# A change to a kernel

A Trainium2 kernel in raw Bass. Each change is traced through the code before it is run; then its result is given, and at the end why.

## The inputs

From the reference program:

~~~python
kernel_name = 'mk_conv_seq_d2_conv_nhwc384_r4_8acd6d'
~~~

The reference program's inputs, by name, type and shape:

~~~text
x: float32 [16, 16, 16, 96]
L0_conv_n1_g: float32 [96]
L0_conv_n1_b: float32 [96]
L0_conv_w_in: float32 [96, 192]
L0_conv_b_in: float32 [192]
L0_conv_k_conv: float32 [3, 3, 1, 192]
L0_conv_on_g: float32 [192]
L0_conv_on_b: float32 [192]
L0_conv_w_out: float32 [192, 96]
L0_conv_b_out: float32 [96]
L0_conv_n2_g: float32 [96]
L0_conv_n2_b: float32 [96]
L0_conv_w1: float32 [96, 384]
L0_conv_b1: float32 [384]
L0_conv_w2: float32 [384, 96]
L0_conv_b2: float32 [96]
L1_conv_norm1_scale: float32 [96]
L1_conv_norm1_bias: float32 [96]
L1_conv_Wu: float32 [96, 96]
L1_conv_bu: float32 [96]
L1_conv_Wg: float32 [96, 96]
L1_conv_bg: float32 [96]
L1_conv_A: float32 [96, 96]
L1_conv_norm2_scale: float32 [96]
L1_conv_norm2_bias: float32 [96]
L1_conv_mlp_w1: float32 [96, 384]
L1_conv_mlp_b1: float32 [384]
L1_conv_mlp_w2: float32 [384, 96]
L1_conv_mlp_b2: float32 [96]
~~~

## The kernel

This version passes the check below. Parts that the changes do not touch are left out, as marked.

~~~python
from contextlib import ExitStack
import concourse.bass as bass
from concourse import mybir
F32 = mybir.dt.float32
F32R = mybir.dt.float32r
ALU = mybir.AluOpType
ACT = mybir.ActivationFunctionType
IMAGES, SIDE, D = 16, 16, 96
INNER, HIDDEN, STEPS = 2 * D, 4 * D, 8
DECAY, GAIN = 0.6, 0.4
P = 128
TOKENS = SIDE * SIDE
TILES = IMAGES // 2
TILE = 2 * TOKENS
CHUNKS = TILE // P
HB = INNER - P
HJ = HIDDEN // P
ROW = SIDE + 2
IMG = (SIDE + 1) * ROW
BANK = 512
AT_A = BANK - IMG
AT_B = ROW + 2
TAPS = [(dy, dx) for dy in (-1, 0, 1) for dx in (-1, 0, 1)]
EPS0, EPS1 = 1e-5, 1e-6
QS = 2 * STEPS - 1
# ... lines 26 to 32 stand in the diff
WO_COPIES = 5
L1_COPIES = 8
# ... lines 35 to 42 left out
def tile_known(t):
    return not isinstance(t, int) or 0 <= t < TILES
def peeled(i, k):
    return isinstance(i, int) and i == k
def is_last(t):
    return peeled(t, TILES - 1)
def wait(engine, sem, count):
    if not isinstance(count, int) or count > 0:
        engine.wait_ge(sem, count)
def build(nc, x, cols_d, rows_d, w0_d, w1_d, mix_d, ident_d, out):
    x_d = x.rearrange("(t i p) f -> t p i f", i=2, p=P)
    out_d = out.rearrange("(t i p) f -> t p i f", i=2, p=P)
    with ExitStack() as ctx:
        def sb(name, cols, dt=F32, rows=P):
            return ctx.enter_context(nc.sbuf_tensor(name, [rows, cols], dt))
# ... lines 58 to 61 left out
        bank = {b: ctx.enter_context(nc.psum_tensor(f"bank{b}", [P, 512], F32)) for b in (0, 1, 4, 5)}
        bank[2], bank[3] = pA[:, 0:BANK], pA[:, BANK:2 * BANK]
        bank[6], bank[7] = pM[:, 0:BANK], pM[:, BANK:2 * BANK]
        pB = bank[1]
        cols = sb("cols", len(COLS))
        rows = sb("rows", 3 * D)
# ... lines 68 to 70 left out
        ident = sb("ident", P)
# ... lines 72 to 77 left out
        wi_h, w1_h, m1_h, ug_h = (sb(n, c, F32R) for n, c in (
            ("wi_h", 384), ("w1_h", 384), ("m1_h", 384), ("ug_h", 2 * D)))
        wi_l, w1_l, m1_l, ug_l = (sb(n, c, F32R) for n, c in (
# ... lines 81 to 91 left out
            return cols[0:n, k:k + 1]
        x_all = sb("x_all", TILES * CHUNKS * D)
# ... lines 94 to 100 stand in the diff
        xc1, xc2 = (sb(f"xc{k}", TILE) for k in (1, 2))
        xh1, xh2, xh3, xh4 = (sb(f"xh{k}", TILE, F32R) for k in (1, 2, 3, 4))
        xl1, xl2, xl3, xl4 = (sb(f"xl{k}", TILE, F32R) for k in (1, 2, 3, 4))
# ... lines 104 to 107 left out
        mcA, mcB = sb("mcA", TILE), sb("mcB", TOKENS)
        xb, x2 = sb("xb", CHUNKS * D), sb("x2", CHUNKS * D)
        xr = sb("xr", CHUNKS * D)
        hid = sb("hid", HJ * TILE)
# ... lines 112 to 118 stand in the diff
            "w1_loaded", "ones_set", "pads_zero", "x_rows_set", "p_zero", "lhs_ready", "lhs_psum", "wi_ready",
            "onb_ready", "wo_psum", "wo_copied", "wo_ready", "brow_ready", "w1_high", "w1_low",
            "x_ones", "trx_first", "p_first_psum", "tap0_first", "conv_first",
            "lhs1_ready", "diag_act", "diag_dve", "diag_pool", "first_b_psum", "first_b_ready", "l1_psum", "l1_copied", "prep_high", "prep_low",
            "x_even_loaded", "x_odd_loaded", "bn1_step", "var1_ready", "ln1_step", "xn1_ready", "trx_done", "x1_split", "x1_lo",
            "p_psum", "tap0_done", "conv_step", "cT_done", "local_ready", "mix_done", "mixed_ready",
# ... lines 125 to 130 stand in the diff
            "hid1_psum", "gelu1_done", "m2_done", "y_ready", "y_stored")}
        block = ctx.enter_context(nc.Block())
        def x_tile(t):
            return x_all[:, bass.ts(t, CHUNKS * D)]
# ... lines 135 to 155 left out
        def ln2_bank(t):
            return bank[1 if is_last(t) else 6]
        def ln3_bank(t):
            return bank[1 if peeled(t, 0) else T_BANK]
# ... lines 160 to 174 stand in the diff
            return rec((0, 0, 1, 0, 1, 0, 1)[k], h)
# ... lines 176 to 199 left out
        def _(sp):
# ... lines 201 to 205 left out
            sp.dma_start(w0[0:D, 0:3 * P], w0_d[0:D, 0:3 * P]).then_inc(s["w_in_loaded"], 16)
            load_x(1)
            sp.wait_ge(*x_landed(1))
            sp.dma_start(w0[:, 3 * P:W0_EARLY], w0_d[:, 3 * P:W0_EARLY]).then_inc(s["w0_loaded"], 16)
            sp.dma_start(w0[:, W0_EARLY:], w0_d[:, W0_EARLY:]).then_inc(s["w0_rest_loaded"], 16)
            sp.dma_start(mix[:, :].rearrange("p (k n) -> p k n", k=2),
                         mix_d.rearrange("(k p) n -> p k n", p=P)).then_inc(s["mix_loaded"], 16)
            sp.dma_start(rows[:, :], rows_d.broadcast_to([P, 3 * D])).then_inc(s["rows_loaded"], 16)
            load_x(2)
# ... lines 215 to 223 stand in the diff
            sp.wait_ge(s["y_stored"], 16 * (TILES + 1))
        @block.gpsimd
        def _(pool):
# ... lines 227 to 241 left out
            def inverse_std(rs, var, step):
                pool.tensor_tensor(rs[:, :], var[:, :], power[:, :], ALU.pow).then_inc(step, 1)
# ... lines 244 to 249 left out
            def add_row(res, v, row, ready):
                pool.tensor_tensor(res.rearrange("p (k c) -> p k c", c=D),
                                   v.rearrange("p (k c) -> p k c", c=D),
                                   row.unsqueeze(1).broadcast_to([P, CHUNKS, D]), ALU.add).then_inc(ready, 1)
# ... lines 254 to 337 left out
                        pool.tensor_tensor(x_tile(e), xr[:, :], x_tile(e), ALU.add).then_inc(s["x3_ready"], 1)
# ... lines 339 to 346 left out
                    setup_w_out()
# ... lines 348 to 355 stand in the diff
                    wait(pool, s["hs_step"], 2 * c + k // 2)
                    pool.tensor_tensor(hs[c % 2][0:D, :], hs[c % 2][0:D, :], moved(c, k)[0:D, :], ALU.add)\
                        .then_inc(s["hs_step"], 1)
            def head(i):
                if i == TILES - 2:
                    ln3_std(0)
                if i == TILES - 1:
                    ln3_std(1)
            def turn():
                add_q(0, 1)
# ... lines 366 to 384 stand in the diff
            act.dma_start(cols[:, :], cols_d).then_inc(s["cols_loaded"], 16)
            act.dma_start(ident[:, :], ident_d).then_inc(s["ident_loaded"], 16)
            def split_high(xc, xh, src, done):
                act.activation(xc, src, ACT.Copy).then_inc(done, 1)
                act.activation(xh, src, ACT.Copy).then_inc(done, 1)
# ... lines 390 to 442 left out
            def setup_m1_high():
                act.activation(m1_h[0:D, :], m1_f[0:D, :], ACT.Copy).then_inc(s["prep_high"], 1)
            def gelu0(g, banks, parts=range(HJ)):
                if 0 in parts:
                    wait(act, s["w2_done"], g)
                for j in parts:
                    act.wait_ge(s["hid_psum"], 3 * g + j + 1)
                    act.activation(hid[:, j * TILE:(j + 1) * TILE], bank[banks[j]][:, :], ACT.Gelu,
# ... lines 451 to 460 stand in the diff
                act.wait_ge(s["ln1_step"], n + 1)
                act.wait_ge(*x_landed(n))
                wait(act, s["trx_done"], n)
                xt = x_tile(n)
                for k in range(2 if peeled(n, 0) else CHUNKS):
                    act.activation(xn1[:, k * D:(k + 1) * D], xt[:, k * D:(k + 1) * D], ACT.Copy,
                                   scale=rs1[:, k:k + 1]).then_inc(s["xn1_ready"], 1)
# ... lines 468 to 577 left out
            def evac_gu(c):
                if tile_known(c):
                    g_bank, u_bank = gu_bank(c)
                    act.wait_ge(s["gu_psum"], 2 * c + 1)
                    wait(act, s["q_ready"], QS * (c - 1))
                    act.activation(th[c % 2][0:D, :], bank[g_bank][0:D, :], ACT.Tanh, bias=B["g_half"][0:D],
                                   scale=0.5).then_inc(s["gu_ready"], 1)
                    act.wait_ge(s["gu_psum"], 2 * c + 2)
                    act.activation(nu[c % 2][0:D, :], bank[u_bank][0:D, :], ACT.Identity,
                                   bias=B["u_neg_half"][0:D], scale=-0.5).then_inc(s["gu_ready"], 1)
            def scale_rows(xn, v, rs, ready, which=range(CHUNKS)):
                for k in which:
                    act.activation(xn[:, k * D:(k + 1) * D], v[:, k * D:(k + 1) * D], ACT.Copy,
                                   scale=rs[:, k:k + 1]).then_inc(ready, 1)
            def normalize3(f):
# ... lines 593 to 609 stand in the diff
                    if peeled(c, 1):
                        gelu0(TILES - 1, M1_BANK, (j,))
                        if j == HJ - 1:
                            act.preload_act_table(ACT.Gelu_apprx_tanh)
                    if tile_known(g):
                        if j == 0:
                            wait(act, s["m2_done"], g)
# ... lines 617 to 641 stand in the diff
                           ones[D:D + 1, :].unsqueeze(1).broadcast_to([1, CHUNKS, P]), ACT.Copy)\
# ... lines 643 to 645 left out
        def _(dve):
            def pairs(v):
                return [v[:, 2 * a * D:2 * (a + 1) * D].rearrange("p (j c) -> p c j", j=2) for a in range(2)]
            def stats(st, var, sources, width, eps, step, ready, t, between=lambda a: None):
                for a, v in enumerate(sources):
                    dve.bn_stats(st[:, 6 * a:6 * a + 6], v).then_inc(step, 1)
                between(0)
                dve.wait_ge(step, 2 * t + 2)
                between(1)
                dve.tensor_scalar(var[:, :], st[:, 2:12:3], 1.0 / width, eps, ALU.mult, ALU.add).then_inc(ready, 1)
# ... lines 656 to 679 left out
            def first_tap(h, k, ready, count, done):
                acc, src = first_views(k, h)
                dve.wait_ge(s[ready], count)
                dve.scalar_tensor_tensor(out=acc, in0=src, scalar=col(f"kA{k}"), in1=acc,
                                         op0=ALU.mult, op1=ALU.add).then_inc(s[done], 1)
            def residual3(e, psum):
                dve.wait_ge(s["x2b_ready"], e + 1)
# ... lines 687 to 696 stand in the diff
                    wait(dve, s["gu_psum"], 2 * f)
                    dve.tensor_tensor(xl3[0:D, :], ln3_bank(f)[0:D, :], xh3[0:D, :].bitcast(F32), ALU.subtract)\
# ... lines 699 to 705 stand in the diff
                wait(dve, s["hid1_psum"], 3 * m)
                for h in range(2):
# ... lines 708 to 719 stand in the diff
                if i == TILES - 1:
                    ln3_stats(1)
            def body0(i):
# ... lines 723 to 790 left out
                if tile_known(m):
# ... lines 792 to 796 left out
                    for k in range(CHUNKS):
                        at = 2 * (k % 2) + k // 2
# ... lines 799 to 804 left out
            def step(c, k, halves=(0, 1)):
                if tile_known(c):
                    if k in (0, 2) and 0 in halves:
                        wait(dve, s["hs_step"], 2 * c - 1 + k // 2)
                    for h in halves:
                        dve.wait_ge(s["step_done"], HALF_STEPS * c + 2 * k + h + 1)
                        dve.scalar_tensor_tensor(out=moved(c, k + 1)[0:D, half(h)], in0=th[c % 2][0:D, half(h)],
                                                 scalar=1.0, in1=step_bank(k, h), op0=ALU.add, op1=ALU.mult)\
                           .then_inc(s["q_ready"], 1)
            def first_h(c):
                dve.wait_ge(s["gu_ready"], 2 * c + 2)
                wait(dve, s["h8_ready"], 2 * (c - 1))
                dve.scalar_tensor_tensor(out=hs[c % 2][0:D, :], in0=th[c % 2][0:D, :], scalar=-1.0,
                                         in1=nu[c % 2][0:D, :], op0=ALU.add, op1=ALU.mult).then_inc(s["q_ready"], 1)
            def last_h(c):
                wait(dve, s["trh_done"], c)
                dve.wait_ge(s["hs_step"], 2 * c + 2)
                for h in range(2):
                    dve.wait_ge(s["q_ready"], QS * c + QS - 1 + h)
                    dve.tensor_tensor(h8[0:D, half(h)], hs[c % 2][0:D, half(h)], q[c % 2][0:D, half(h)], ALU.add)\
                       .then_inc(s["h8_ready"], 1)
            def turn():
                for k in range(4):
# ... lines 828 to 841 stand in the diff
                    wait(dve, s["ln4_step"], m)
                    for h in range(2):
                        dve.wait_ge(s["trh_done"], m + 1 + h)
                        dve.tensor_tensor(x4[:, chunks(h)], last_bank(h)[:, 0:2 * D], x_tile(m)[:, chunks(h)], ALU.add)\
                           .then_inc(s["x4_ready"], 1)
                        dve.wait_ge(s["x4_ready"], m + 1 + h)
                        dve.bn_stats(st4[:, 6 * h:6 * h + 6], pairs(x4)[h]).then_inc(s["bn4_step"], 1)
# ... lines 849 to 891 stand in the diff
            run(dve, body0, body1, turn, head)
        @block.tensor
        def _(pe):
            def wc0(name, lo=0, hi=None, n=P):
                a, b = W0[name]
                return w0[0:n, a + lo:b if hi is None else a + hi]
            def wc1(name, lo=0, hi=None, n=P):
                a, b = W1[name]
                return w1[0:n, a + lo:b if hi is None else a + hi]
            def setup_w_in():
# ... lines 902 to 904 left out
                pe.matmul(bank[5][0:D + 1, 0:P], lhs_bA[:, :], ident[:, :], start=False, stop=True,
                          skip_group_check=True)
                pe.matmul(bank[5][0:D + 1, P:P + HB], lhs_bB[0:HB, :], ident[0:HB, 0:HB], start=False, stop=True,
                          skip_group_check=True)
# ... lines 909 to 950 left out
            def setup2():
                pe.matmul(bank[7][0:D, 0:384], lhs_m1[0:D, :], wc1("m1", n=D), start=True, stop=True)\
                  .then_inc(s["l1_psum"], 1)
            def transposes(dst, src, done, parts=range(CHUNKS)):
                for k in parts:
# ... lines 956 to 966 stand in the diff
                return pe.matmul(dst, wl, xh, start=False, stop=last)
            def mlp1(g, j, psum):
                if j == 0:
                    pe.wait_ge(s["x2_split"], 2 * g + 2)
                    wait(pe, s["gelu_done"], 3 * g)
# ... lines 972 to 978 left out
            def mlp2(e, j, psum, parts=range(CHUNKS)):
                if 0 in parts:
                    pe.wait_ge(s["gelu_done"], 3 * e + max(j + 1, 2))
                for k in parts:
                    last = pe.matmul(psum[:, k * D:(k + 1) * D],
                                     hid[:, j * TILE + k * P:j * TILE + (k + 1) * P],
                                     wc0("w2", j * D, (j + 1) * D), start=(j == 0 and k == 0),
                                     stop=(j == HJ - 1), skip_group_check=True)
                if j == HJ - 1 and CHUNKS - 1 in parts:
                    last.then_inc(s["w2_done"], 1)
            def ln3_transposes(f, parts=range(CHUNKS)):
                if 0 in parts:
                    pe.wait_ge(s["xn3_ready"], 4 * f + 4)
                    if peeled(f, 0):
                        pe.wait_ge(s["conv_step"], conv_count(TILES - 1, 8, 1))
                    elif peeled(f, 1):
                        pe.wait_ge(s["gelu_done"], 3 * (TILES - 2) + 1)
                    else:
                        wait(pe, s["x4_ready"], f - 1)
                transposes(ln3_bank(f), xn3, s["tr3_done"], parts)
            def gu(f, k):
# ... lines 1000 to 1008 left out
            def ln2_transposes(g, parts=range(CHUNKS)):
                if 0 in parts:
# ... lines 1011 to 1014 left out
                    elif not is_last(g):
                        pe.wait_ge(s["gelu_done"], 3 * g)
                transposes(ln2_bank(g), xn2, s["tr2_done"], parts)
            def rec_step(c, k, halves=(0, 1)):
                if tile_known(c):
                    if peeled(c, 0) and k == 0:
                        pe.wait_ge(s["mc_ready"], 2 * TILES)
                    for h in halves:
                        pe.wait_ge(s["q_ready"], QS * c + max(2 * k + h, 1))
                        pe.matmul(step_bank(k, h), a_half[0:D, :], moved(c, k)[0:D, half(h)],
                                  start=k not in (1, 3), stop=True, skip_group_check=True)\
                          .then_inc(s["step_done"], 1)
            passes = ((wi_h, xh1), (wi_l, xh1), (wi_h, xl1))
            def w_in_wait(f, n):
# ... lines 1029 to 1205 left out
            def turn():
                last = TILES - 1
                rec_step(0, 0)
                mlp2(last - 1, 0, bank[7])
                rec_step(0, 1)
                mlp2(last - 1, 1, bank[7])
                rec_step(0, 2)
                ln3_transposes(1)
# ... lines 1214 to 1330 stand in the diff
    "s3": "L1_conv_norm1_scale", "c3": "L1_conv_norm1_bias", "bu": "L1_conv_bu", "bg": "L1_conv_bg",
    "s4": "L1_conv_norm2_scale", "c4": "L1_conv_norm2_bias"}
def kernel(**inputs):
# ... lines 1334 to 1354 left out
    rows = np.concatenate([a["L0_conv_b_out"], a["L0_conv_b2"], a["L1_conv_mlp_b2"]])[None, :]
# ... lines 1356 to 1369 left out
    at = np.arange(SIDE)
# ... lines 1371 to 1382 left out
~~~

## The check

Each version is built for the chip and then run in the instruction-level simulator with its race detector on. The run must end, and the outputs must be finite and agree with the reference within bounds. A version can fail by a data race, a semaphore race, a deadlock, NaN or inf, wrong values, a read of memory that it has not written, or a refusal by the build. The simulator fills memory that was never written with NaN and refuses most reads of bytes that still belong to an earlier tile.

## Change 1, to the kernel above

~~~diff
--- before.py
+++ after.py
@@ -26,7 +26,9 @@
 HALF_STEPS = 2 * (STEPS - 1)
 T_BANK = 0
 V_BANK = 6
-M1_BANK = (V_BANK, 7, 1)
+M1_BANK = (7, 1, 0)
+M1_NEXT = (7, 1, 4)
+VIA_DRAM = 3
 M1_LAST = (2, 3, 1)
 REC_BANK = (4, 2, 5, 3)
 P_BANKS = 5
@@ -94,7 +96,7 @@
         st1, var1, rs1 = sb("st1", 12), sb("var1", 4), sb("rs1", 4)
         st2, var2, rs2, ng2 = sb("st2", 12), sb("var2", 4), sb("rs2", 4), sb("ng2", 4)
         stm, varm, rsm = sb("stm", 12), sb("varm", 4), sb("rsm", 4)
-        st3, var3, rs3 = sb("st3", 12), sb("var3", 4), sb("rs3", 4)
+        st3, var3, rs3 = sb("st3", 12 * TILES), sb("var3", 4 * TILES), sb("rs3", 4 * TILES)
         st4, var4, rs4 = sb("st4", 12), sb("var4", 4), sb("rs4", 4)
         power, minus = (sb(n, 4) for n in ("power", "minus"))
         xn1, xn2, xn3, xn4 = (sb(f"xn{k}", CHUNKS * D) for k in (1, 2, 3, 4))
@@ -112,7 +114,11 @@
         th, nu, hs, q = ([sb(f"{n}{k}", TILE) for k in range(2)] for n in ("th", "nu", "hs", "q"))
         q_one, q_three = sb("q_one", TILE), sb("q_three", TILE)
         h8 = sb("h8", TILE)
-        x4, x4b, y = sb("x4", CHUNKS * D), sb("x4b", CHUNKS * D), sb("y", CHUNKS * D)
+        x4, y = sb("x4", CHUNKS * D), sb("y", CHUNKS * D)
+        x4b = [sb(f"x4b{k}", CHUNKS * D) for k in range(2)]
+        blocks3, blocks4 = sb("blocks3", CHUNKS * D), sb("blocks4", CHUNKS * D)
+        xt3, xt4 = sb("xt3", TILE), sb("xt4", TILE)
+        moved3, moved4 = (nc.dram_tensor(f"moved{k}", (D, TILE), F32, kind="Internal").ap() for k in (3, 4))
         hid1 = sb("hid1", HJ * TILE)
         s = {n: sem(n) for n in (
             "cols_loaded", "ident_loaded", "w_in_loaded", "rows_loaded", "w0_loaded", "w0_rest_loaded", "mix_loaded",
@@ -125,6 +131,7 @@
             "bnm_step", "varm_ready", "lnm_step", "mtr_done", "mc_ready", "wout_done", "xb_ready", "x2_ready",
             "bn2_step", "var2_ready", "ln2_step", "xn2_ready", "x2b_ready", "tr2_done", "x2_split", "x2_lo",
             "hid_psum", "gelu_done", "w2_done", "xr_ready", "x3_ready",
+            "blocks3_done", "moved3_stored", "xt3_loaded", "blocks4_done", "moved4_stored", "xt4_loaded",
             "bn3_step", "var3_ready", "ln3_step", "xn3_ready", "tr3_done", "x3_split", "x3_lo", "gu_psum",
             "gu_ready", "step_done", "q_ready", "hs_step", "h8_ready", "trh_done", "x4_ready",
             "bn4_step", "var4_ready", "ln4_step", "xn4_ready", "x4b_ready", "tr4_done", "x4_split", "x4_lo",
@@ -160,15 +167,23 @@
         def w_out_bank(t):
             return bank[1 if t >= TILES - 1 else 0]
         def m1_bank(t, j):
-            return bank[(M1_LAST if is_last(t) else M1_BANK)[j]]
+            return bank[(M1_LAST if is_last(t) else M1_NEXT if t == TILES - 2 else M1_BANK)[j]]
         def last_bank(h):
             return bank[(T_BANK, 5)[h]]
         def x4_count(t):
             return t + 2 if is_last(t) else t + 1
+        def ln3_cols(v, t, w):
+            return v[:, w * t:w * (t + 1)]
+        def by_block(xn, k):
+            return xn[:, :].rearrange("p (b k j) -> p k b j", b=3, k=CHUNKS)[:, k]
+        def landed(xt):
+            return xt[0:D, :].rearrange("c (g k i) -> c g k i", g=4, k=CHUNKS)
+        def in_place(v):
+            return v[0:D, :].rearrange("c (k g i) -> c g k i", g=4, k=CHUNKS)
         def chunks(h):
             return slice(2 * h * D, 2 * (h + 1) * D)
         def gu_bank(t):
-            return (2, 3) if peeled(t, 0) else M1_BANK[1:]
+            return (2, 3) if peeled(t, 0) else (V_BANK, 1) if peeled(t, 1) else (7, 1)
         def moved(c, k):
             return {0: hs[c % 2], 1: q_one, 3: q_three}.get(k, q[c % 2])
         def step_bank(k, h):
@@ -215,9 +230,33 @@
             sp.dma_start(w1[:, :], w1_d).then_inc(s["w1_loaded"], 16)
             for t in range(3, TILES):
                 load_x(t)
-            for t in range(TILES - 1):
+            def store_blocks(blocks, moved, done, stored, loaded, a):
+                sp.wait_ge(s[done], a + 1)
+                wait(sp, s[loaded], 16 * a)
+                to = moved.rearrange("(b j) (g n) -> g j b n", b=3, g=4)
+                for g in range(4):
+                    sp.dma_start(to[g], blocks[32 * g:32 * (g + 1), :].rearrange("j (b n) -> j b n", b=3))\
+                      .then_inc(s[stored], 16)
+            def load_moved(xt, moved, stored, loaded, free, count, a):
+                sp.wait_ge(s[stored], 64 * (a + 1))
+                wait(sp, s[free], count)
+                sp.dma_start(xt[0:D, :], moved).then_inc(s[loaded], 16)
+            def store_y(t):
                 sp.wait_ge(s["y_ready"], t + 1)
                 sp.dma_start(out_d[t], y[:, :].rearrange("p (i f) -> p i f", i=2)).then_inc(s["y_stored"], 16)
+            for c in range(1, TILES + 1):
+                n, m, p = c + 2, c - 1, c - 3
+                if VIA_DRAM <= n < TILES:
+                    store_blocks(blocks3, moved3, "blocks3_done", "moved3_stored", "xt3_loaded", n - VIA_DRAM)
+                if tile_known(p):
+                    store_y(p)
+                if tile_known(m) and not is_last(m):
+                    store_blocks(blocks4, moved4, "blocks4_done", "moved4_stored", "xt4_loaded", m)
+                if VIA_DRAM <= n < TILES:
+                    load_moved(xt3, moved3, "moved3_stored", "xt3_loaded", "x3_lo", n if n > VIA_DRAM else 0, n - VIA_DRAM)
+                if tile_known(m) and not is_last(m):
+                    load_moved(xt4, moved4, "moved4_stored", "xt4_loaded", "x4_lo", m, m)
+            store_y(TILES - 2)
             for h in range(2):
                 sp.wait_ge(s["y_ready"], TILES + h)
                 sp.dma_start(out_d[TILES - 1][:, h, :], y[:, chunks(h)]).then_inc(s["y_stored"], 16)
@@ -348,8 +387,9 @@
             def ln3_std(n):
                 if tile_known(n):
                     pool.wait_ge(s["var3_ready"], n + 1)
-                    wait(pool, s["xn3_ready"], 4 * n)
-                    inverse_std(rs3, var3, s["ln3_step"])
+                    inverse_std(ln3_cols(rs3, n, 4), ln3_cols(var3, n, 4), s["ln3_step"])
+            def low_in_place(lo, v, hi):
+                return pool.tensor_tensor(in_place(lo), landed(v), in_place(hi).bitcast(F32), ALU.subtract)
             def add_q(c, k):
                 if tile_known(c):
                     pool.wait_ge(s["q_ready"], QS * c + 2 * k + 1)
@@ -366,19 +406,28 @@
                 add_q(0, 3)
                 body0(TILES + 1)
                 ln3_std(2)
+                ln3_std(3)
             def body1(i):
-                n, c, m = i + 2, i, i - 1
+                f, c, m, u = i + 1, i, i - 1, i - 2
+                if tile_known(u) and not is_last(u):
+                    pool.wait_ge(s["x4_split"], u + 1)
+                    wait(pool, s["hid1_psum"], 3 * u)
+                    low_in_place(xl4, xt4, xh4).then_inc(s["x4_lo"], 1)
                 if tile_known(m):
                     pool.wait_ge(s["var4_ready"], m + 1)
                     wait(pool, s["xn4_ready"], 4 * m)
                     inverse_std(rs4, var4, s["ln4_step"])
+                if tile_known(f) and f >= VIA_DRAM:
+                    pool.wait_ge(s["x3_split"], f + 1)
+                    wait(pool, s["gu_psum"], 2 * f)
+                    low_in_place(xl3, xt3, xh3).then_inc(s["x3_lo"], 1)
                 add_q(c, 1)
                 add_q(c, 3)
-                ln3_std(n)
                 if tile_known(m):
-                    wait(pool, s["y_ready"], m)
+                    wait(pool, s["y_ready"], m - 1)
                     pool.wait_ge(s["x4_ready"], x4_count(m))
-                    add_row(x4b[:, :], x4[:, :], rows[:, 2 * D:3 * D], s["x4b_ready"])
+                    add_row(x4b[m % 2][:, :], x4[:, :], rows[:, 2 * D:3 * D], s["x4b_ready"])
+                ln3_std(i + 3)
             run(pool, body0, body1, turn, head)
         @block.scalar
         def _(act):
@@ -451,10 +500,14 @@
                                    bias=B[f"b1_{j}"]).then_inc(s["gelu_done"], 1)
             def split3(f):
                 if tile_known(f):
-                    act.wait_ge(s["tr3_done"], f + 1)
                     wait(act, s["x3_lo"], f)
                     wait(act, s["gu_psum"], 2 * f)
-                    act.activation(xh3[0:D, :], ln3_bank(f)[0:D, :], ACT.Copy).then_inc(s["x3_split"], 1)
+                    if f < VIA_DRAM:
+                        act.wait_ge(s["tr3_done"], f + 1)
+                        act.activation(xh3[0:D, :], ln3_bank(f)[0:D, :], ACT.Copy).then_inc(s["x3_split"], 1)
+                    else:
+                        act.wait_ge(s["xt3_loaded"], 16 * (f - VIA_DRAM + 1))
+                        act.activation(in_place(xh3), landed(xt3), ACT.Copy).then_inc(s["x3_split"], 1)
             def normalize1(n):
                 if not tile_known(n):
                     return
@@ -593,17 +646,36 @@
                 if tile_known(f):
                     act.wait_ge(s["ln3_step"], f + 1)
                     act.wait_ge(s["x3_ready"], f + 1)
-                    wait(act, s["tr3_done"], f)
-                    scale_rows(xn3, x_tile(f), rs3, s["xn3_ready"])
+                    wait(act, s["tr3_done"], min(f, VIA_DRAM))
+                    if f < VIA_DRAM:
+                        scale_rows(xn3, x_tile(f), ln3_cols(rs3, f, 4), s["xn3_ready"])
+                    else:
+                        wait(act, s["blocks3_done"], f - VIA_DRAM)
+                        scale_blocks(xn3, x_tile(f), ln3_cols(rs3, f, 4), s["xn3_ready"])
+            def scale_blocks(xn, v, rs, ready):
+                for k in range(CHUNKS):
+                    act.activation(by_block(xn, k), v[:, k * D:(k + 1) * D].rearrange("p (b j) -> p b j", b=3), ACT.Copy,
+                                   scale=rs[:, k:k + 1]).then_inc(ready, 1)
             def normalize4(m):
                 if tile_known(m):
                     act.wait_ge(s["ln4_step"], m + 1)
                     act.wait_ge(s["x4_ready"], x4_count(m))
-                    wait(act, s["tr4_done"], m)
-                    scale_rows(xn4, x4, rs4, s["xn4_ready"], range(2) if is_last(m) else range(CHUNKS))
+                    wait(act, s["blocks4_done"], m)
+                    if is_last(m):
+                        scale_rows(xn4, x4, rs4, s["xn4_ready"], range(2))
+                    else:
+                        scale_blocks(xn4, x4, rs4, s["xn4_ready"])
+            def split4(u):
+                if tile_known(u) and not is_last(u):
+                    act.wait_ge(s["xt4_loaded"], 16 * (u + 1))
+                    wait(act, s["x4_lo"], u)
+                    wait(act, s["hid1_psum"], 3 * u)
+                    act.activation(in_place(xh4), landed(xt4), ACT.Copy).then_inc(s["x4_split"], 1)
             def turn():
                 split3(1)
                 body0(TILES + 1)
+                evac_gu(1)
+                normalize3(2)
             def body1(i):
                 f, c, m, g = i + 1, i, i - 1, i - 2
                 def gelu(j):
@@ -617,25 +689,21 @@
                         act.wait_ge(s["hid1_psum"], 3 * g + j + 1)
                         act.activation(hid1[:, j * TILE:(j + 1) * TILE], m1_bank(g, j)[:, :],
                                        ACT.Gelu_apprx_tanh, bias=B[f"m1_{j}"]).then_inc(s["gelu1_done"], 1)
-                evac_gu(c)
+                split4(g)
+                split3(f)
+                normalize3(i + 2)
                 gelu(0)
-                normalize3(f)
                 gelu(1)
+                normalize4(m)
                 gelu(2)
-                normalize4(m)
-                split3(f)
+                evac_gu(f)
                 if is_last(m):
                     wait(act, s["x4_lo"], m)
                     wait(act, s["hid1_psum"], 3 * m)
                     for h in range(2):
-                        act.wait_ge(s["tr4_done"], m + 1 + h)
+                        act.wait_ge(s["tr4_done"], 1 + h)
                         act.activation(xh4[0:D, half(h)], last_bank(h)[0:D, half(0)], ACT.Copy)\
                            .then_inc(s["x4_split"], 1)
-                elif tile_known(m):
-                    act.wait_ge(s["tr4_done"], m + 1)
-                    wait(act, s["x4_lo"], m)
-                    wait(act, s["hid1_psum"], 3 * m)
-                    act.activation(xh4[0:D, :], bank[T_BANK][0:D, :], ACT.Copy).then_inc(s["x4_split"], 1)
             act.preload_act_table(ACT.Gelu)
             act.wait_ge(s["ones_set"], 1)
             act.activation(xc1[D:D + 1, :].rearrange("p (k c) -> p k c", c=P),
@@ -687,10 +755,21 @@
                 dve.wait_ge(s["x3_ready"], e)
                 dve.wait_ge(s["w2_done"], e + 1)
                 dve.tensor_tensor(x_tile(e), psum[:, 0:384], x_tile(e), ALU.add).then_inc(s["x3_ready"], 1)
-            def ln3_stats(n, between=lambda h: None):
-                dve.wait_ge(s["x3_ready"], n + 1)
-                wait(dve, s["ln3_step"], n)
-                stats(st3, var3, pairs(x_tile(n)), D, EPS1, s["bn3_step"], s["var3_ready"], n, between)
+            def ln3_stats(n):
+                if tile_known(n):
+                    dve.wait_ge(s["x3_ready"], n + 1)
+                    stats(ln3_cols(st3, n, 12), ln3_cols(var3, n, 4), pairs(x_tile(n)), D, EPS1, s["bn3_step"],
+                          s["var3_ready"], n)
+            def turn_blocks3(n):
+                if tile_known(n) and n >= VIA_DRAM:
+                    dve.wait_ge(s["xn3_ready"], 4 * n + 4)
+                    wait(dve, s["moved3_stored"], 64 * (n - VIA_DRAM))
+                    dve.transpose(blocks3[:, :], xn3[:, :]).then_inc(s["blocks3_done"], 1)
+            def turn_blocks4(m):
+                if tile_known(m) and not is_last(m):
+                    dve.wait_ge(s["xn4_ready"], 4 * m + 4)
+                    wait(dve, s["moved4_stored"], 64 * m)
+                    dve.transpose(blocks4[:, :], xn4[:, :]).then_inc(s["blocks4_done"], 1)
             def ln3_low(f):
                 if tile_known(f):
                     dve.wait_ge(s["x3_split"], f + 1)
@@ -699,7 +778,8 @@
                        .then_inc(s["x3_lo"], 1)
             def ln4_last(m):
                 dve.wait_ge(s["ln4_step"], m + 1)
-                dve.wait_ge(s["tr4_done"], m)
+                dve.wait_ge(s["blocks4_done"], m)
+                dve.wait_ge(s["x4_lo"], m)
                 for k in (2, 3):
                     dve.tensor_scalar(xn4[:, k * D:(k + 1) * D], x4[:, k * D:(k + 1) * D], rs4[:, k:k + 1], None,
                                       ALU.mult).then_inc(s["xn4_ready"], 1)
@@ -708,12 +788,6 @@
                     dve.wait_ge(s["x4_split"], m + 1 + h)
                     dve.tensor_tensor(xl4[0:D, half(h)], last_bank(h)[0:D, half(0)], xh4[0:D, half(h)].bitcast(F32),
                                       ALU.subtract).then_inc(s["x4_lo"], 1)
-            def ln4_low(m):
-                if tile_known(m) and not is_last(m):
-                    dve.wait_ge(s["x4_split"], m + 1)
-                    wait(dve, s["hid1_psum"], 3 * m)
-                    dve.tensor_tensor(xl4[0:D, :], bank[T_BANK][0:D, :], xh4[0:D, :].bitcast(F32), ALU.subtract)\
-                       .then_inc(s["x4_lo"], 1)
             def head(i):
                 if i == TILES - 2:
                     ln3_stats(0)
@@ -828,14 +902,21 @@
                     step(0, k)
                 ln3_low(1)
                 step(0, 4)
+                ln3_stats(2)
                 residual3(TILES - 2, bank[7])
-                ln3_stats(2, between=lambda h: step(0, 5, [h]))
+                ln3_stats(3)
+                step(0, 5)
+                first_h(1)
                 step(0, 6)
                 last_h(0)
+            def store_sum(p):
+                dve.wait_ge(s["x4b_ready"], p + 1)
+                wait(dve, s["y_stored"], 16 * p)
+                dve.wait_ge(s["m2_done"], p + 1)
+                dve.tensor_tensor(y[:, :], bank[V_BANK][:, 0:384], x4b[p % 2][:, :], ALU.add).then_inc(s["y_ready"], 1)
             def body1(i):
-                n, f, c, m, g = i + 2, i + 1, i, i - 1, i - 2
-                if tile_known(c):
-                    first_h(c)
+                f, c, m, g, p = i + 1, i, i - 1, i - 2, i - 3
+                step(c, 0)
                 if is_last(m):
                     wait(dve, s["xn4_ready"], 4 * m)
                     wait(dve, s["x4b_ready"], m)
@@ -849,43 +930,44 @@
                     dve.wait_ge(s["bn4_step"], 2 * m + 2)
                     dve.tensor_scalar(var4[:, :], st4[:, 2:12:3], 1.0 / D, EPS1, ALU.mult, ALU.add)\
                        .then_inc(s["var4_ready"], 1)
+                    store_sum(p)
                     ln4_last(m)
-                elif tile_known(m):
+                    store_sum(g)
+                    return
+                if tile_known(m):
                     dve.wait_ge(s["trh_done"], m + 1)
                     wait(dve, s["xn4_ready"], 4 * m)
                     wait(dve, s["x4b_ready"], m)
                     dve.tensor_tensor(x4[:, :], bank[T_BANK][:, 0:384], x_tile(m), ALU.add)\
                        .then_inc(s["x4_ready"], 1)
+                step(c, 1)
+                if tile_known(m):
                     wait(dve, s["ln4_step"], m)
                     dve.wait_ge(s["x4_ready"], m + 1)
-                    stats(st4, var4, pairs(x4), D, EPS1, s["bn4_step"], s["var4_ready"], m,
-                          between=lambda h: step(c, 0, [h]))
-                else:
-                    step(c, 0)
-                step(c, 1)
+                    stats(st4, var4, pairs(x4), D, EPS1, s["bn4_step"], s["var4_ready"], m)
                 step(c, 2)
+                if peeled(f, 2):
+                    ln3_low(f)
+                turn_blocks3(i + 2)
+                if peeled(c, 2):
+                    residual3(TILES - 1, bank[V_BANK])
+                if tile_known(p):
+                    if is_last(g):
+                        dve.wait_ge(s["x4b_ready"], g + 1)
+                        wait(dve, s["y_stored"], 16 * g)
+                        for h in range(2):
+                            dve.wait_ge(s["m2_done"], g + 1 + h)
+                            dve.tensor_tensor(y[:, chunks(h)], bank[(V_BANK, 7)[h]][:, 0:2 * D],
+                                              x4b[g % 2][:, chunks(h)], ALU.add).then_inc(s["y_ready"], 1)
+                    else:
+                        store_sum(p)
                 step(c, 3)
-                ln3_low(f)
-                if tile_known(n):
-                    ln3_stats(n)
+                turn_blocks4(m)
                 step(c, 4)
-                if peeled(c, 1):
-                    residual3(TILES - 1, bank[V_BANK])
-                if is_last(g):
-                    dve.wait_ge(s["x4b_ready"], g + 1)
-                    wait(dve, s["y_stored"], 16 * g)
-                    for h in range(2):
-                        dve.wait_ge(s["m2_done"], g + 1 + h)
-                        dve.tensor_tensor(y[:, chunks(h)], bank[(V_BANK, 7)[h]][:, 0:2 * D], x4b[:, chunks(h)], ALU.add)\
-                           .then_inc(s["y_ready"], 1)
-                elif tile_known(g):
-                    dve.wait_ge(s["x4b_ready"], g + 1)
-                    wait(dve, s["y_stored"], 16 * g)
-                    dve.wait_ge(s["m2_done"], g + 1)
-                    dve.tensor_tensor(y[:, :], bank[V_BANK][:, 0:384], x4b[:, :], ALU.add)\
-                       .then_inc(s["y_ready"], 1)
+                ln3_stats(i + 3)
                 step(c, 5)
-                ln4_low(m)
+                if tile_known(f):
+                    first_h(f)
                 step(c, 6)
                 if tile_known(c):
                     last_h(c)
@@ -956,11 +1038,6 @@
                     last = pe.transpose(dst[0:D, k * P:(k + 1) * P], src[:, k * D:(k + 1) * D], ident[:, :])
                     if k == CHUNKS - 1:
                         last.then_inc(done, 1)
-            def last_three(dst, wh, wl, xh, xl):
-                pe.matmul(dst, wh, xh, start=True, stop=False)
-                pe.matmul(dst, wl, xh, start=False, stop=False)
-                pe.wait_ge(s["x4_lo"], TILES + 1)
-                return pe.matmul(dst, wh, xl, start=False, stop=True)
             def three_passes(dst, wh, wl, xh, xl, first=True, last=True):
                 pe.matmul(dst, wh, xh, start=first, stop=False)
                 pe.matmul(dst, wh, xl, start=False, stop=False)
@@ -1214,117 +1291,119 @@
                 rec_step(0, 3)
                 ln2_transposes(last)
                 rec_step(0, 4)
+                gu(1, 0)
                 mlp2(last - 1, 2, bank[7])
-                rec_step(0, 5)
-                pe.wait_ge(s["x3_ready"], last)
-                gu(1, 0)
-                rec_step(0, 6)
                 pe.wait_ge(s["x2_split"], 2 * TILES)
                 gu(1, 1)
-            def ln4_transposes(m, parts=range(CHUNKS)):
-                if 0 in parts:
-                    pe.wait_ge(s["xn4_ready"], 4 * m + 4)
-                    pe.wait_ge(s["x4_ready"], x4_count(m))
-                    if tile_known(m + 2):
-                        pe.wait_ge(s["x3_lo"], m + 3)
-                if is_last(m):
-                    for k in range(CHUNKS):
-                        last = pe.transpose(last_bank(k // 2)[0:D, (k % 2) * P:(k % 2 + 1) * P],
-                                            xn4[:, k * D:(k + 1) * D], ident[:, :])
-                        if k % 2 == 1:
-                            last.then_inc(s["tr4_done"], 1)
-                else:
-                    transposes(bank[T_BANK], xn4, s["tr4_done"], parts)
+                rec_step(0, 5)
+                rec_step(0, 6)
+            def ln4_transposes(m):
+                pe.wait_ge(s["xn4_ready"], 4 * m + 4)
+                pe.wait_ge(s["x4_ready"], x4_count(m))
+                for k in range(CHUNKS):
+                    last = pe.transpose(last_bank(k // 2)[0:D, (k % 2) * P:(k % 2 + 1) * P],
+                                        xn4[:, k * D:(k + 1) * D], ident[:, :])
+                    if k % 2 == 1:
+                        last.then_inc(s["tr4_done"], 1)
+            def h_transposes(m):
+                if not tile_known(m):
+                    return
+                if peeled(m, 1):
+                    pe.wait_ge(s["gelu_done"], 3 * TILES)
+                elif m > 1:
+                    pe.wait_ge(s["gelu1_done"], 3 * (m - 1))
+                for k in range(CHUNKS):
+                    if k % 2 == 0:
+                        pe.wait_ge(s["h8_ready"], 2 * m + 1 + k // 2)
+                    dst = last_bank(k // 2)[:, (k % 2) * D:(k % 2 + 1) * D] if is_last(m) else \
+                        bank[T_BANK][:, k * D:(k + 1) * D]
+                    last = pe.transpose(dst, h8[0:D, k * P:(k + 1) * P], ident[0:D, 0:D])
+                    if k == CHUNKS - 1 or is_last(m) and k == 1:
+                        last.then_inc(s["trh_done"], 1)
             def body1(i):
-                f, c, m, g = i + 1, i, i - 1, i - 2
+                f, c, m, g, p = i + 1, i, i - 1, i - 2, i - 3
                 def m1(j):
-                    if j > 0 and tile_known(c):
-                        pe.wait_ge(s["gu_ready"], 2 * c + j)
+                    if j < 2 and tile_known(c):
+                        pe.wait_ge(s["gu_ready"], 2 * c + 1 + j)
+                    if j == 2 and tile_known(m) and not is_last(m):
+                        pe.wait_ge(s["x4_ready"], m + 1)
                     if peeled(c, 1):
+                        if j == 0:
+                            pe.wait_ge(s["x3_ready"], TILES - 1)
+                        if j == 2:
+                            pe.wait_ge(s["x3_lo"], VIA_DRAM)
                         mlp1(TILES - 1, j, bank[M1_BANK[j]])
                     if tile_known(g):
                         if j == 0 and is_last(g):
                             pe.wait_ge(s["x4_split"], TILES + 1)
                         elif j == 0:
+                            pe.wait_ge(s["x4_split"], g + 1)
+                        w = slice(P * j, P * (j + 1))
+                        dst = m1_bank(g, j)[:, :]
+                        pe.matmul(dst, m1_h[0:D, w], xh4[0:D, :], start=True, stop=False)
+                        pe.matmul(dst, m1_l[0:D, w], xh4[0:D, :], start=False, stop=False)
+                        if is_last(g):
+                            pe.wait_ge(s["x4_lo"], TILES + 1)
+                        elif j == 0:
                             pe.wait_ge(s["x4_lo"], g + 1)
-                            if peeled(g, 0):
-                                pe.wait_ge(s["x3_ready"], TILES)
-                            wait(pe, s["y_ready"], g)
-                        w = slice(P * j, P * (j + 1))
-                        passes4 = last_three if is_last(g) else three_passes
-                        passes4(m1_bank(g, j)[:, :], m1_h[0:D, w], m1_l[0:D, w],
-                                xh4[0:D, :], xl4[0:D, :]).then_inc(s["hid1_psum"], 1)
-                def m2(j, k):
-                    if peeled(c, 1):
-                        mlp2(TILES - 1, j, bank[V_BANK], [k])
-                    if is_last(g):
-                        if k == 0:
-                            pe.wait_ge(s["gelu1_done"], 3 * g + j + 1)
-                        if j == 0 and k == 0:
-                            pe.wait_ge(s["y_ready"], g)
-                        last = pe.matmul(bank[(V_BANK, 7)[k // 2]][:, (k % 2) * D:(k % 2 + 1) * D],
-                                         hid1[:, j * TILE + k * P:j * TILE + (k + 1) * P],
-                                         wc1("m2", j * D, (j + 1) * D), start=(j == 0 and k % 2 == 0),
-                                         stop=(j == HJ - 1), skip_group_check=True)
-                        if j == HJ - 1 and k % 2 == 1:
-                            last.then_inc(s["m2_done"], 1)
-                    elif tile_known(g):
-                        if k == 0:
-                            pe.wait_ge(s["gelu1_done"], 3 * g + j + 1)
-                        last = pe.matmul(bank[V_BANK][:, k * D:(k + 1) * D],
-                                         hid1[:, j * TILE + k * P:j * TILE + (k + 1) * P],
-                                         wc1("m2", j * D, (j + 1) * D), start=(j == 0 and k == 0),
-                                         stop=(j == HJ - 1), skip_group_check=True)
-                        if j == HJ - 1 and k == CHUNKS - 1:
-                            last.then_inc(s["m2_done"], 1)
+                        pe.matmul(dst, m1_h[0:D, w], xl4[0:D, :], start=False, stop=True).then_inc(s["hid1_psum"], 1)
+                def m2(u, *places):
+                    for at in places:
+                        j, k = at // CHUNKS, at % CHUNKS
+                        if u == -1:
+                            mlp2(TILES - 1, j, bank[V_BANK], [k])
+                        elif tile_known(u):
+                            if k == 0:
+                                pe.wait_ge(s["gelu1_done"], 3 * u + j + 1)
+                            if at == 0:
+                                if u == 0:
+                                    pe.wait_ge(s["x3_ready"], TILES)
+                                else:
+                                    pe.wait_ge(s["y_ready"], u)
+                            whole = not is_last(u)
+                            dst = bank[V_BANK][:, k * D:(k + 1) * D] if whole else \
+                                bank[(V_BANK, 7)[k // 2]][:, (k % 2) * D:(k % 2 + 1) * D]
+                            last = pe.matmul(dst, hid1[:, j * TILE + k * P:j * TILE + (k + 1) * P],
+                                             wc1("m2", j * D, (j + 1) * D), start=j == 0 and (k == 0 if whole else k % 2 == 0),
+                                             stop=(j == HJ - 1), skip_group_check=True)
+                            if j == HJ - 1 and (k == CHUNKS - 1 or not whole and k == 1):
+                                last.then_inc(s["m2_done"], 1)
+                if tile_known(g) and is_last(g):
+                    for j in range(HJ):
+                        m1(j)
+                    m2(g, *range(12))
+                    return
+                for h in range(2):
+                    rec_step(c, 0, [h])
+                    m2(p, 8 + h)
+                m2(p, 10, 11)
+                h_transposes(m)
+                rec_step(c, 1)
+                if peeled(f, 2):
+                    ln3_transposes(f)
                 m1(0)
-                if is_last(m):
-                    wait(pe, s["x4_lo"], m)
-                    for k in range(CHUNKS):
-                        if k % 2 == 0:
-                            pe.wait_ge(s["h8_ready"], 2 * m + 1 + k // 2)
-                        last = pe.transpose(last_bank(k // 2)[:, (k % 2) * D:(k % 2 + 1) * D],
-                                            h8[0:D, k * P:(k + 1) * P], ident[0:D, 0:D])
-                        if k % 2 == 1:
-                            last.then_inc(s["trh_done"], 1)
-                elif tile_known(m):
-                    wait(pe, s["x4_lo"], m)
-                    for k in range(CHUNKS):
-                        if k % 2 == 0:
-                            pe.wait_ge(s["h8_ready"], 2 * m + 1 + k // 2)
-                        last = pe.transpose(bank[T_BANK][:, k * D:(k + 1) * D], h8[0:D, k * P:(k + 1) * P],
-                                            ident[0:D, 0:D])
-                    last.then_inc(s["trh_done"], 1)
+                rec_step(c, 2)
                 m1(1)
-                rec_step(c, 0)
+                rec_step(c, 3)
                 m1(2)
-                rec_step(c, 1)
-                for k in range(CHUNKS):
-                    if tile_known(f):
-                        ln3_transposes(f, [k])
-                    m2(0, k)
                 for h in range(2):
-                    rec_step(c, 2, [h])
-                    m2(1, h)
+                    rec_step(c, 4, [h])
+                    m2(g, h)
+                if tile_known(f):
+                    pe.wait_ge(s["gelu1_done"] if g >= 0 else s["gelu_done"], 3 * (g % TILES) + 2)
+                    gu(f, 0)
+                m2(g, 2, 3)
+                if tile_known(f):
+                    gu(f, 1)
                 for h in range(2):
-                    rec_step(c, 3, [h])
-                    m2(1, 2 + h)
+                    rec_step(c, 5, [h])
+                    m2(g, 4 + h)
+                for h in range(2):
+                    rec_step(c, 6, [h])
+                    m2(g, 6 + h)
                 if is_last(m):
                     ln4_transposes(m)
-                for h in range(2):
-                    rec_step(c, 4, [h])
-                    m2(2, h)
-                for k in range(CHUNKS):
-                    if tile_known(m) and not is_last(m):
-                        ln4_transposes(m, [k])
-                    if k < 2:
-                        m2(2, 2 + k)
-                rec_step(c, 5)
-                if tile_known(f):
-                    gu(f, 0)
-                rec_step(c, 6)
-                if tile_known(f):
-                    gu(f, 1)
+                    m2(g, 8, 9, 10, 11)
             run(pe, body0, body1, turn)
 VECTORS = {
     "n1_g": "L0_conv_n1_g", "n1_b": "L0_conv_n1_b", "n2_g": "L0_conv_n2_g", "n2_b": "L0_conv_n2_b",
~~~

### Trace

1. Hunks in the diff's order.
- Constants: M1_BANK becomes (7, 1, 0), M1_NEXT (7, 1, 4), and VIA_DRAM = 3.
- Buffers: st3/var3/rs3 grow to one slice per tile. x4b is doubled. blocks3/4, xt3/4 and DRAM moved3/4 are new, with six semaphores.
- Helpers: `ln3_cols`, `by_block`, `landed`, `in_place`, new `gu_bank`.
- SP: store_blocks, load_moved and store_y interleaved for c = 1..8.
- Pool: low parts of tiles via DRAM, ln3_std moved three ahead.
- ACT: split3 and split4 read xt3/xt4; normalize3, normalize4 and evac_gu are moved.
- DVE: ln3_stats without `between`, turn_blocks3/4, store_sum. `first_h(1)` enters turn before `step(0, 6)`; `first_h(f)` enters body1 before `step(c, 6)`.
- PE: `last_three` is removed, h_transposes and m2(u, places) are new, and the order within body1 changes.

2. Does the block layout come back as a transpose? `by_block` puts channel 32b+j of chunk k at column 128b+32k+j. The 32×32 DVE transpose gives blocks[32g+j, 128b+32k+i]. The store writes moved[32b+j, 128g+32k+i]. `landed` reads (g k i) and `in_place` writes (k g i), so column 128k+32g+i receives token 128k+32g+i. The values are right. All partition steps in SBUF go through dim 0, with the g blocking done by four DMAs.

3. Is moved3 ordered? Store a waits `s[loaded]` at 16a. Load a waits stored at 64(a+1), the full count of four DMAs. For a = 1 these are 16 and 128. blocks3 is rewritten only after 64(n-3). xt3 for n = 4 waits x3_lo 4, which follows Pool's read, and that Pool instruction waited for x3_split. Each count closes a reuse.

4. Is xn3 reused safely? normalize3(3) waits tr3_done 3, and normalize3(4) waits blocks3_done 1. turn_blocks3(3) waits xn3_ready 16. Ordered.

5. Bank 0: h_transposes(0) waits h8_ready 1, which comes behind ln3_low(1) on DVE. ln3_transposes(2) waits x4_ready 1. mlp1(7, 2) waits x4_ready 1 and x3_lo 3. h_transposes(1) waits gelu_done 24. A middle trip m = 4 waits gelu1_done 9, and m1(2) there waits x4_ready 5. At m = 7, M1_NEXT leaves bank 0 for the last tile and uses bank 4, after h8_ready has shown the recurrence over.

6. Does the first trip deadlock? In body1(1), PE runs rec_step(1,0), h_transposes(0), rec_step(1,1), then ln3_transposes(2). DVE adds x4(0) before step(1,1), so x4_ready 1 arrives. ACT split3(2) then runs, DVE ln3_low(2) follows step(1,2), and m1(2) gets x3_lo 3. gu(2,0) waits gelu_done 3·7+2 = 23, which is met by gelu(1) of tile 7. first_h(2) follows step(1,5) and needs gu_ready 6, which evac_gu(2) gives. No cycle appears.

7. Last trips: at i = 8 PE does m2(5, 8..11), h_transposes(7), m1 of tile 6, m2(6, 0..7), ln4_transposes(7), m2(6, 8..11). DVE does store_sum(5), ln4_last, store_sum(6) and returns. At i = 9 tile 7 is stored. No tile is missing.

8. Now q_ready, since first_h was moved but its semaphore is shared with step. Old counts for tile 0: first_h(0) → 1, step(0,k,h) → 2k+h+2, so step(0,6,0) → 14 and step(0,6,1) → 15. last_h waits `QS * c + QS - 1 + h`, with QS = 15: 14 and 15, an exact match.

9. New counts: first_h(0) → 1, step(0,5,1) → 13, first_h(1) → 14, step(0,6,0) → 15, step(0,6,1) → 16. last_h is not changed. For h = 0 it passes at 14, which first_h(1) gives; for h = 1 it passes at 15, which step(0,6,0) gives. Neither wait covers the step that wrote the half being read.

10. Is it really the same memory? step(0,6,h) writes `moved(c, k + 1)` = moved(0,7) = q[0], half h. last_h reads `q[c % 2][0:D, half(h)]`. Yes, a read after write on DVE.

11. Could another wait in last_h close it? `trh_done` with c = 0 is skipped. `hs_step` 2 is given by Pool's add_q(0,1) and add_q(0,3), which wait q_ready 3 and 7. Nothing orders the write's completion before the read. The Trainium skill's Vector engine page says the DRAIN does not make a same-engine read-after-write safe and asks for a semaphore. It also says that one intervening DVE op removed the measured staleness, so silicon values may well be right; yet that is no semaphore order.

12. Does it recur? For c = 1, the total after tile 0 is 16 with first_h(1) included, so step(1,k,h) for k ≤ 5 keeps 17+2k+h. With first_h(2) → 29, step(1,6,0) → 30 and step(1,6,1) → 31, while last_h(1) waits 29 and 30. Every c from 0 to 6 has the gap. For c = 7, first_h(8) is absent and step(7,6,0) → 120 matwould need a recount: total before it is 16+15·6+12+1 = 119, so the half counts are taken again in step 13.

13. Correction for c = 7: after tile 6 the total is 15·7+1 = 106, step(7,5,1) → 118, step(7,6,0) → 119, step(7,6,1) → 120. last_h(7) waits 119 and 120. Only the last tile is exact.

14. Other users of q_ready: rec_step(c+1, 0) waits QS(c+1)+1, now met by step(c,6,1), which is after first_h(c+1) on DVE; fine. evac_gu(2) waits 15 while step(0,6,1), reader of th[0], is 16. It is also behind gu_psum 5, and gu(2,0) follows rec_step(1,4), which waited q_ready 23. Closed.

15. Operands: Pool touches only SBUF in low_in_place, and the 4-D patterns fit. The body of `run` is left out; integer trips 1..9 are what the tile counts need.

16. Weighing: banks, DRAM hand-over and layout hold. The shifted q_ready count leaves last_h(0) reading q[0] with no semaphore behind the write, on every schedule, first in turn. A detector that demands a semaphore for same-engine read after write should report a data race there. The remaining doubt is whether it accepts DVE's in-order completion with one instruction between.

Verdict before the run: it fails with a data race (chance of passing: 17 in 100).

### Result

The version failed with a data race.

~~~text
RaceCondition: Single-core race (core 0)
READ(q0) without proper synchronization with prior op WRITE(q0) which is DVE instruction #271, but this READ is only synchronized with DVE instructions through #270.
Prior Instruction I-1811 : DVE TensorScalarPtr wait:S[step_done]>=13 out=[dt.float32@q0_set:[[512, 96], [1, 256]]] in=[dt.float32@th0_set:[[512, 96], [1, 256]], 1, dt.float32@pA_set:[[1024, 96], [1, 256]]] op0=AluOpType.add reverse0=False op1=AluOpType.mult reverse1=False apply_transpose=False is_tensor_scalar_addr=False is_scalar_tensor_tensor=True is_tensor_tensor_scan=False negate_second_output=False  update:S[q_ready]++1
Current Instruction I-1816 : DVE TensorTensor wait:S[q_ready]>=14 out=[dt.float32@h8_set:[[512, 96], [1, 256]]] in=[dt.float32@hs0_set:[[512, 96], [1, 256]], dt.float32@q0_set:[[512, 96], [1, 256]]] op=AluOpType.add  update:S[h8_ready]++1
~~~

## Trying a fix

Step 9 found it: the write I-1811 (`step_done` 13, DVE #271) is step(0,6,0), raising `q_ready` to 15, while I-1816 waits for 14, covering only #270, `first_h(1)`. `last_h` must count the early `first_h`, except in the last tile; `evac_gu`'s count for `th` is short likewise.

~~~diff
--- before.py
+++ after.py
@@ -633,5 +633,5 @@
                     g_bank, u_bank = gu_bank(c)
                     act.wait_ge(s["gu_psum"], 2 * c + 1)
-                    wait(act, s["q_ready"], QS * (c - 1))
+                    wait(act, s["q_ready"], QS * (c - 1) + min(c - 1, 1))
                     act.activation(th[c % 2][0:D, :], bank[g_bank][0:D, :], ACT.Tanh, bias=B["g_half"][0:D],
                                    scale=0.5).then_inc(s["gu_ready"], 1)
@@ -895,5 +895,5 @@
                 dve.wait_ge(s["hs_step"], 2 * c + 2)
                 for h in range(2):
-                    dve.wait_ge(s["q_ready"], QS * c + QS - 1 + h)
+                    dve.wait_ge(s["q_ready"], QS * (c + 1) + h - (1 if is_last(c) else 0))
                     dve.tensor_tensor(h8[0:D, half(h)], hs[c % 2][0:D, half(h)], q[c % 2][0:D, half(h)], ALU.add)\
                        .then_inc(s["h8_ready"], 1)
~~~

For tiles 0 to 6 `last_h` now waits for 15(c+1)+h, exactly step(c,6,h); tile 7 keeps 119 and 120. `evac_gu(2)` waits for 16, which its `gu_psum` wait already implies, so neither wait should deadlock. The early `first_h` stays. The remaining risk is a second race that this first one hid, in the DRAM hand-over, the bank reuse or left-out lines. Chance of passing: 72 in 100.

The patched version passed the check.

The passing run confirms `last_h`'s new counts, which cure the fault; the patched version was not run on a chip. The early `first_h` stays, and nothing of the change is given up. "covering only #270" should read through #270. `evac_gu(2)`'s old count of 15 was short by one, but likely harmless, as step 14 argues, so that hunk adds a wait already implied. No run tested it alone.

## Why change 1 failed

The rule is the message's: a same-engine read needs synchronization that reaches the write. Before the change, `first_h(c)` headed `body1`, after the previous tile's `last_h`, so the counts matched.

On a chip (not run), `step(0, 6)`'s second half stands between write and read, and the page measured that one intervening DVE op removes the staleness. By that measurement only the checker objects, though the page promises no order.

The trace in hindsight. The verdict before the run was right, and steps 9 and 10 decided it. Step 12 is false in "step(7,6,0) → 120" and in giving 119 as the total before it: 16+15·6 is 106, plus 12 is 118, and that step then gives 119. Step 13 puts this right, and its 119 and 120 for `last_h(7)` are exact, as the patched version keeps them. Step 15's trips rest on the left-out `run`. The result settles step 16's doubt: the checker does not accept DVE order with one instruction between. The patched version's pass agrees with the bank, DRAM and layout steps, as far as the simulator shows. No second fault was named.

To carry over. When an instruction that increments a shared semaphore is moved past others that increment it, recount each absolute wait on that semaphore, waits on the same Vector engine included, and check which increment now meets it.
